# A change to a kernel

A Trainium2 kernel in raw Bass. Each change is traced through the code before it is run; then its result is given, and at the end why.

## The inputs

From the reference program:

~~~python
kernel_name = 'mk_flamingo_gated_d4_seqx_r8_3b4ec9'
~~~

The reference program's inputs, by name, type and shape:

~~~text
x: float32 [4, 512, 128]
ctx_1024: float32 [4, 77, 128]
mask_Bx1xSxS2_ff0: float32 [4, 1, 512, 77]
mask_1x1xSxS2_ik1: int32 [1, 1, 512, 77]
mask_Bx1x1xS2_fk0: float32 [4, 1, 1, 77]
g_xattn: float32 [4]
g_ffn: float32 [4]
L0_xattn_Wq: float32 [128, 128]
L0_xattn_bq: float32 [128]
L0_xattn_Wk: float32 [128, 128]
L0_xattn_bk: float32 [128]
L0_xattn_Wv: float32 [128, 128]
L0_xattn_bv: float32 [128]
L0_xattn_Wo: float32 [128, 128]
L0_xattn_bo: float32 [128]
L0_ffn_w_gate: float32 [352, 128]
L0_ffn_w_up: float32 [352, 128]
L0_ffn_w_down: float32 [128, 352]
L1_xattn_wo_w: float32 [128, 128]
L1_xattn_wo_b: float32 [128]
L1_ffn_router_w: float32 [8, 128]
L1_ffn_router_b: float32 [8]
L1_ffn_w1: float32 [8, 128, 512]
L1_ffn_b1: float32 [8, 512]
L1_ffn_w2: float32 [8, 512, 128]
L1_ffn_b2: float32 [8, 128]
L1_ffn_gamma: float32 [128]
L1_ffn_beta: float32 [128]
L2_xattn_Wq: float32 [8, 8]
L2_xattn_Wk: float32 [8, 8]
L2_xattn_Wv: float32 [8, 8]
L2_xattn_Wo: float32 [128, 128]
L2_xattn_bo: float32 [128]
L2_ffn_weight: float32 [128, 128]
L2_ffn_bias: float32 [128]
L3_xattn_WQ: float32 [128, 128]
L3_xattn_WK: float32 [128, 128]
L3_xattn_WV: float32 [128, 128]
L3_xattn_WO: float32 [128, 128]
L3_ffn_router_w: float32 [16, 128]
L3_ffn_bias: float32 [16]
L3_ffn_gate_w: float32 [16, 128, 128]
L3_ffn_up_w: float32 [16, 128, 128]
L3_ffn_down_w: float32 [16, 128, 128]
L3_ffn_sh_gate_w: float32 [128, 256]
L3_ffn_sh_up_w: float32 [128, 256]
L3_ffn_sh_down_w: float32 [256, 128]
~~~

## The kernel

This version passes the check below. Parts that the changes do not touch are left out, as marked.

~~~python
from contextlib import ExitStack
import numpy as np
import concourse.bass as bass
from concourse import mybir
F32 = mybir.dt.float32
F32R = mybir.dt.float32r
BF16 = mybir.dt.bfloat16
I32 = mybir.dt.int32
ALU = mybir.AluOpType
ACT = mybir.ActivationFunctionType
AX_X = mybir.AxisListType.X
B, S, D = 4, 512, 128
# ... lines 13 to 17 left out
L = 4
N = L * B
# ... lines 20 to 80 left out
def program(nc, a, out):
    with ExitStack() as ctx:
# ... lines 83 to 107 left out
        with ExitStack() as lent:
            vs = lent.enter_context(nc.sbuf_tensor("vs", [K, N, D], F32))
# ... lines 110 to 203 left out
        q_parts = nc.dram_tensor("q_parts", [N, 2, P, S], F32, kind="Internal").ap()
        k_parts = nc.dram_tensor("k_parts", [N, 2, P, GK], F32, kind="Internal").ap()
# ... lines 206 to 214 left out
        dve_chain, act_chain, pool_chain = sem("dve_chain"), sem("act_chain"), sem("pool_chain")
# ... lines 216 to 220 left out
        km_ready, m1_taken, m3_scaled, m3_rows, moe_split, moe_lo = [sem(n) for n in (
            "km_ready", "m1_taken", "m3_scaled", "m3_rows", "moe_split", "moe_lo")]
# ... lines 223 to 226 left out
        s_ps, max_done, m_split, mT_ps, mT_ready, st_ps, exp_done, pv_done, o_out, oT_ps, att_done, \
            attT_ps, attT_ready, y_ps, y_done = [sem(n) for n in (
                "s_ps", "max_done", "m_split", "mT_ps", "mT_ready", "st_ps", "exp_done", "pv_done", "o_out",
# ... lines 230 to 276 left out
        def tail_bank(n, h): return 4 if n == B - 1 else 7 if n == N - 1 and h == 1 else 3
# ... lines 278 to 306 left out
        def _(sp):
# ... lines 308 to 331 left out
            def values_in(n):
                if n >= 3:
                    sp.wait_ge(pv_done, NV * (n - 2))
                sp.wait_ge(v_out[n // B], 16 * len(RUNS))
                sp.dma_start(VN[:, n % 3, :, :].rearrange("p c d -> p (c d)"), v_parts[n // B, :, n % B]).then_inc(vn_in[n % 3], 16)
            def queries_in(n):
                if n >= 2:
                    sp.wait_ge(q_hi, n + 1)
                    sp.dma_start(q_parts[n, 0], hiT[:, n % 2, :].bitcast(F32)).then_inc(q_hi_out[n % 2], 16)
                    sp.wait_ge(q_lo, n + 1)
                    sp.dma_start(q_parts[n, 1], loT[:, n % 2, :].bitcast(F32)).then_inc(q_lo_out[n % 2], 16)
                if n >= 3:
                    sp.wait_ge(st_ps, NCH * (n - 2))
                for part in range(3):
                    if part % 2 == 0:
                        sp.wait_ge((q_hi_out, q_lo_out)[part // 2][n % 2], 16 * (n // 2 + 1))
                    sp.dma_start(QG[32 * part:32 * part + 32, n % 3, :, :].bitcast(F32),
                                 q_parts[n, part // 2].rearrange("(g r) q -> r g q", g=G)).then_inc(qg_in[n % 3], 16)
            def store(b):
                sp.wait_ge(x_final, b + 1)
                sp.dma_start(out[b].rearrange("(t p) d -> p t d", p=P),
                             x[:, b * TPB:(b + 1) * TPB, :]).then_inc(stored, 16)
            def next_mask(i):
                if i >= 1:
                    sp.wait_ge(m1_taken, i)
                if i == 0:
                    sp.dma_start(m1s[:, 0:GK], a["rep"]).then_inc(ld_m1, 16)
                elif i <= B:
                    sp.dma_start(m1s[0:K, :], a["m1T"][i - 1]).then_inc(ld_m1, 16)
                else:
                    sp.dma_start(m1s[0:K, :].bitcast(I32), a["m2T"]).then_inc(ld_m1, 16)
            sp.wait_ge(const_set, 3)
            next_mask(0)
            def key_constants(r, done):
                sp.dma_start(KG[96:P, r, :, :].rearrange("p g k -> p (g k)").bitcast(F32), kst).then_inc(done, 16)
            keys_out(0)
            sp.wait_ge(ld_neg, 16)
            key_constants(0, neg_first)
            keys_out(1)
            keys_in(0)
            queries_in(0)
            key_constants(1, neg_in)
            key_constants(2, neg_in)
            keys_in(1)
            queries_in(1)
            ffn0_weights()
            maxima_in(sp, 0, (0, 1))
            values_in(0)
            values_in(1)
            keys_out(2)
            keys_in(2)
            values_in(2)
            def later_weights():
                sp.dma_start(m3f[:, :, :], a["m3"].partition_broadcast(P)).then_inc(ld_const, 16)
                sp.dma_start(repb[:, :], a["repb"]).then_inc(ld_const, 16)
                sp.dma_start(w1s[:, :], a["w1"]).then_inc(ld_ffn1, 16)
                sp.dma_start(w2s[:, :, :], a["w2"].rearrange("(c p) d -> p c d", p=P)).then_inc(ld_ffn1, 16)
                sp.dma_start(w8[:, :], a["w8"]).then_inc(ld_ffn1, 16)
            for l in range(L):
                for k in range(-2, B):
                    if k + 2 < B and l * B + k + 2 >= 2:
                        queries_in(l * B + k + 2)
                    if l == 0 and k in (-1, 1, 3):
# ... lines 395 to 400 stand in the diff
                        next_mask(4 + (k + 1) // 2)
                    if l == 2 and k == -1:
                        sp.wait_ge(f1_ps, B)
                        sp.dma_start(mst[:, :, :], a["moe_gate"]).then_inc(ld_moe, 16)
                        sp.dma_start(low[:, :, :], a["low"].partition_broadcast(P)).then_inc(ld_moe, 16)
                    if l == 2 and k == 1:
                        sp.wait_ge(moe_lo, 1)
                        sp.dma_start(mst[:, :, :], a["moe_up"]).then_inc(ld_moe, 16)
                    if k >= 0 and l * B + k + 3 < N:
                        keys_out(l * B + k + 3)
                        keys_in(l * B + k + 3)
                    if k == 0 and l + 1 < L:
# ... lines 413 to 419 stand in the diff
            def weights_in(b, e):
                k = b * NE + e
                if e == 0:
                    sp.wait_ge(cT_ready, b + 1)
                    sp.dma_start(c_parts[b].rearrange("e (t p) -> t e p", p=P), cT[:, b % 2, :]).then_inc(c_out[b], 16)
                    sp.wait_ge(c_out[b], 16)
                if k >= CRING:
                    sp.wait_ge(sc_done, k - CRING + 1)
                else:
                    sp.wait_ge(st_ps, NCH * N)
                sp.dma_start(cb[:, k % CRING, :], c_parts[b, e].partition_broadcast(P)).then_inc(cb_in[k % CRING], 16)
            for b in range(B):
                for e in range(NE):
                    weights_in(b, e)
                    if b >= 1 and e == 13:
                        store(b - 1)
            store(B - 1)
            sp.wait_ge(stored, 16 * B)
        @block.gpsimd
        def _(pool):
            link = linker(pool, pool_chain)
            pool.memset(wst[:, 0:2, 2, :], 0.0).then_inc(const_set, 1)
            pool.memset(m1s[:, :], 0.0).then_inc(const_set, 1)
            pool.memset(PT[:, :, :], 0.0).then_inc(const_set, 1)
            pool.wait_ge(const_set, 3)
            pool.memset(QG[96:P, 2, :, :].bitcast(F32), 1.0).then_inc(const_set, 1)
            pool.wait_ge(const_set, 4)
            def key_rows(n):
                l, b = n // B, n % B
                pool.wait_ge(k_lo, l + 1)
                if n >= 2:
                    pool.wait_ge(k_out[n % 2], 32 * (n // 2))
                for dst, src in ((kmH, kcH), (kmL, kcL)):
                    last = pool.tensor_tensor(
                        dst[:, n % 2, :].rearrange("p (h k) -> p h k", k=K),
                        src[:, l, b * K:(b + 1) * K].bitcast(F32).unsqueeze(1).to_broadcast([P, HG, K]),
                        groupsel[:, :].unsqueeze(2).to_broadcast([P, HG, K]), ALU.mult)
                last.then_inc(km_ready, 1)
            def split_maxima(n):
                pool.wait_ge(max_done, 4 * TPB * (n + 1))
                if n >= 1:
                    pool.wait_ge(mT_ps, n)
                m = mraw[:, n % 2, :, :].rearrange("p i (g h) -> p g h i", h=HG)
                link(pool.tensor_copy(mhl[:, :, 0, :, :].bitcast(F32R), m))
                pool.tensor_tensor(mhl[:, :, 1, :, :].bitcast(F32R), m, mhl[:, :, 0, :, :], ALU.subtract).then_inc(m_split, 1)
            def mask_parts(i):
                pool.wait_ge(ld_m1, 16 * (i + 1))
                if i == 0:
                    pool.tensor_copy(rep[:, :], m1s[:, 0:GK]).then_inc(m1_taken, 1)
                elif i <= B:
                    hi, lo = m1_of(i - 1)
                    link(pool.tensor_copy(hi[:, (i - 1) % 2, :], m1s[:, :]))
                    pool.tensor_tensor(lo[:, (i - 1) % 2, :], m1s[:, :], hi[:, (i - 1) % 2, :].bitcast(F32), ALU.subtract).then_inc(m1_taken, 1)
                else:
                    pool.tensor_scalar(m2T[:, :], m1s[:, :].bitcast(I32), 0.0, -1e20, ALU.is_equal, ALU.mult).then_inc(m1_taken, 1)
            def last_masks():
                pool.wait_ge(ld_const, 48)
                link(pool.tensor_scalar(m3f[:, :, :], m3f[:, :, :], -1e9 / SCALE[3], None, ALU.mult))
                link(pool.tensor_copy(m3h[:, :, :], m3f[:, :, :]))
                link(pool.tensor_scalar(m3h[:, :, :], m3h[:, :, :].bitcast(F32), pick[:, 0:1], None, ALU.mult))
                pool.tensor_tensor(m3f[:, :, :], m3f[:, :, :], m3h[:, :, :].bitcast(F32), ALU.subtract).then_inc(m3_scaled, 1)
                pool.wait_ge(m3_scaled, 1)
            def mask_rows(n):
# ... lines 483 to 489 stand in the diff
            def split_experts(hi, lo, n):
                pool.wait_ge(ld_moe, 16 * (2 + n))
                pool.tensor_copy(hi[:, :, :], mst[:, :, :]).then_inc(moe_split, 1)
                pool.wait_ge(moe_split, n + 1)
                pool.tensor_tensor(lo[:, :, :], mst[:, :, :], hi[:, :, :].bitcast(F32),
                                   ALU.subtract).then_inc(moe_lo, 1)
            def split_down(j):
                if j == 0:
                    pool.wait_ge(ld_down, 16)
                    pool.wait_ge(km_ready, N)
                s = slice(6 * j, 6 * j + 6)
                pool.tensor_copy(dwH[:, s, :], dwS[:, s, :]).then_inc(dw_hi, 1)
                pool.wait_ge(dw_hi, j + 1)
                pool.tensor_tensor(dwL[:, s, :], dwS[:, s, :], dwH[:, s, :].bitcast(F32), ALU.subtract).then_inc(dw_lo, 1)
            ln_count, shifts = [0], [0]
            def refine(m, nb=1):
                b = m[1]
                s = slice(b * TPB, (b + nb) * TPB)
                v, t, y = nhv[:, s], nt[:, s], rs[:, s]
                ln_count[0] += nb
                pool.wait_ge(stats_ready, LN_ORDER.index(m) + nb)
                for step in range(3):
                    link(pool.tensor_tensor(t, v, y, ALU.mult))
                    link(pool.tensor_tensor(t, t, y, ALU.mult))
                    link(pool.tensor_scalar(t, t, 1.5, None, ALU.add))
                    ins = pool.tensor_tensor(y, y, t, ALU.mult)
                    if step < 2:
                        link(ins)
                ins.then_inc(rstd_ready, nb)
            def refine_third(m, step):
                s = slice(m[1] * TPB, (m[1] + 1) * TPB)
                v, t, y = nhv[:, s], nt[:, s], rs[:, s]
                if step == 0:
                    pool.wait_ge(stats_ready, LN_ORDER.index(m) + 1)
                link(pool.tensor_tensor(t, v, y, ALU.mult))
                link(pool.tensor_tensor(t, t, y, ALU.mult))
                link(pool.tensor_scalar(t, t, 1.5, None, ALU.add))
                ins = pool.tensor_tensor(y, y, t, ALU.mult)
                if step < 2:
                    link(ins)
                else:
                    ins.then_inc(rstd_ready, 1)
            def shift(m):
                b = m[1]
                s = slice(b * TPB, (b + 1) * TPB)
                shifts[0] += 1
                pool.wait_ge(rstd_ready, BY_POOL.index(m) + 1)
                link(pool.tensor_tensor(nsh[:, s], mv[:, s, 0], rs[:, s], ALU.mult))
                pool.tensor_scalar(nsh[:, s], nsh[:, s], -1.0, None, ALU.mult).then_inc(nsh_ready, 1)
            def work_of(j):
                v, nb = job_of(j)
                w = [qw[:, i, 0:nb * 16].rearrange("p (b e) -> p b e", e=16) for i in range(2)]
                s = [qs2[:, j % 2, i, 0:nb].unsqueeze(2).to_broadcast([P, nb, 16]) for i in range(2)]
                return v, w, s
            def quantise_begun(j):
                v, w, s = work_of(j)
                pool.wait_ge(z_scales, j + 1)
                if j >= 1:
                    wait_job(pool, j - 1)
                pool.tensor_tensor(w[0], v, s[1], ALU.mult).then_inc(z_scaled, 1)
            def quantise_ended(j):
                v, w, s = work_of(j)
                pool.wait_ge(z_steps, j + 1)
                link(pool.tensor_tensor(w[0], w[0], w[1], ALU.add))
                link(pool.tensor_tensor(w[0], w[0], w[1], ALU.subtract))
                pool.tensor_tensor(v, w[0], s[0], ALU.mult).then_inc(wq_ready if j < 3 else xq_done, 1)
            def multiply(j):
                h = fh[:, j % 3, :, :].rearrange("p t (n e) -> p (t n) e", e=16)
                v = qh[:, j % 2, 0, :].rearrange("p (n e) -> p n e", e=16)
                pool.wait_ge(hq_scaled, j + 1)
                pool.tensor_tensor(h, v, hscale[:, j % 3, :].unsqueeze(2).to_broadcast([P, 44, 16]),
                                   ALU.mult).then_inc(hq_done, 1)
            pool.wait_ge(ld_const, 16)
            key_rows(0)
            for w in range(3):
                last = pool.tensor_tensor(
                    l2w[:, w, :].rearrange("p (h e) -> p h e", e=DH),
                    l2rep[:, w:w + 1, :].to_broadcast([P, H, DH]),
                    headsel[:, :].unsqueeze(2).to_broadcast([P, H, DH]), ALU.mult)
            last.then_inc(l2w_ready, 1)
            key_rows(1)
            refine((0, 2), 2)
            pool.wait_ge(ld_ident, 16)
            pool.tensor_copy(identb[:, :], ident[:, :]).then_inc(const_set, 1)
            key_rows(2)
# ... lines 575 to 594 stand in the diff
                        multiply(0)
                    if l == 2 and k == -1:
                        refine((5, 2))
                        shift((5, 2))
# ... lines 599 to 606 stand in the diff
                        last_masks()
                    if l == 2 and k == 0:
                        split_experts(gH, gL, 0)
                    if l == 2 and k == 1:
                        split_experts(uH, uL, 1)
                    if k >= 1 and (l in (0, 1) or k < B):
# ... lines 613 to 620 stand in the diff
                    for j in range(1, T // 2):
                        multiply(j)
                    refine((2, 2))
                    shift((2, 2))
                if l == 1:
                    for m in LN_ORDER[4 * B:6 * B]:
                        if m not in OWN and m not in ((5, 2), (5, B - 1)):
                            refine(m)
                            shift(m)
                if l == 2:
                    for b in (1, 2):
                        refine((7, b))
                        shift((7, b))
                if l == 3:
                    for n, (b, e) in enumerate(STEPS):
                        if e < NE:
                            k = b * NE + e
                            pool.wait_ge(s3_done, n + 1)
                            pool.wait_ge(cb_in[k % CRING], 16 * (k // CRING + 1))
                            pool.tensor_tensor(sg[:, n % 3, :], sg[:, n % 3, :], cb[:, k % CRING, :], ALU.mult).then_inc(sc_done, 1)
                        if n in ROOT_AT:
                            refine_third((8, B - 1), ROOT_AT[n])
                        if n == SHIFT_AT:
                            shift((8, B - 1))
        @block.scalar
        def _(act):
            link = linker(act, act_chain)
            act.dma_start(cst[:, :], a["cst"]).then_inc(ld_const, 16)
            act.dma_start(ident[:, :], a["ident"]).then_inc(ld_ident, 16)
            def kv_out(l):
                act.wait_ge(kv_ps, 2 * l + 1)
                act.activation(kcH[:, l, :], ps[:, 4 + l % 2, 0:B * K], ACT.Identity,
                               bias=bk[:, l:l + 1]).then_inc(k_hi, 1)
                act.wait_ge(kv_ps, 2 * l + 2)
                dst = vs[:, l * B:(l + 1) * B, :]
                act.activation(dst, ps[0:K, 6 + l % 2, :].rearrange("p (b d) -> p b d", b=B), ACT.Identity).then_inc(v_evac, 1)
            act.wait_ge(ld_const, 16)
            act.activation(tg[:, :], gates, ACT.Tanh).then_inc(tg_ready, 1)
            kv_out(0)
            act.dma_start(rows[:, :, :], a["rows"].partition_broadcast(P)).then_inc(ld_rows, 16)
            act.dma_start(v_parts[0], a["vn"].unsqueeze(1).to_broadcast([P, B, NV * VC])).then_inc(v_fill[0], 16)
            kv_out(1)
            def xT_out(t, b):
                act.wait_ge(xT_ps, nT(t, b) + 1)
                act.activation(xnT[:, b, :], ps[:, 6, :], ACT.Identity).then_inc(xT_ready, 1)
            def normalise_out(m):
                act.wait_ge(shift_of(m), shift_count(m))
                for i in range(m[1] * TPB, (m[1] + 1) * TPB):
                    ins = act.activation(xn[:, i, :], x[:, i, :], ACT.Identity, bias=nsh[:, i:i + 1], scale=rs[:, i:i + 1])
                ins.then_inc(xn_ready, 1)
            def normalise_tile(m, i):
                if i == 0:
                    act.wait_ge(shift_of(m), shift_count(m))
                t = m[1] * TPB + i
                ins = act.activation(xn[:, t, :], x[:, t, :], ACT.Identity, bias=nsh[:, t:t + 1], scale=rs[:, t:t + 1])
                if i == TPB - 1:
                    ins.then_inc(xn_ready, 1)
            def sums_out(n, h):
                act.wait_ge(pv_done, 4 * (4 * n + 2 * h + 2))
                if n >= 1:
                    act.wait_ge(oT_ps, 2 * (n - 1) + h + 1)
                act.activation(o_sb[0:114, h, :], ps[0:114, 6 + h, :], ACT.Copy).then_inc(o_out, 1)
# ... lines 683 to 688 left out
            def input_high(b):
                act.wait_ge(xT_ready, nT(7, b) + 1)
                if b < 2:
                    act.wait_ge(q_hi_out[b], 8 * N)
                    act.wait_ge(q_lo_out[b], 8 * N)
# ... lines 694 to 880 left out
            def ffn3():
# ... lines 882 to 896 left out
                sums_out(N - 1, 1)
                for n in range(NS):
# ... lines 899 to 906 left out
                    if n == LATE_OUT:
                        attT_out(N - 1)
# ... lines 909 to 925 left out
        def _(dve):
# ... lines 927 to 937 left out
            def job_scales(j):
                v, nb = job_of(j)
                if j == 0:
                    dve.wait_ge(ld_ffn, 80)
                if j >= 2:
                    wait_job(dve, j - 2)
                if j >= 3:
                    dve.wait_ge(xn_ready, LN_OF[0] + j - 2)
                s = [qs2[:, j % 2, i, 0:nb] for i in range(2)]
                link(dve.tensor_reduce(s[0], v, AX_X, ALU.max, apply_absolute_value=True))
                quant_scales(s[0], s[1]).then_inc(z_scales, 1)
            def job_steps(j):
                nb = job_of(j)[1]
                w = [qw[:, i, 0:nb * 16] for i in range(2)]
                dve.wait_ge(z_scaled, j + 1)
                link(dve.tensor_scalar(w[1].bitcast(I32), w[0].bitcast(I32), EXP_BITS, None, ALU.bitwise_and))
                dve.tensor_scalar(w[1], w[1], 1.0, 1.5 * 2.0 ** 22, ALU.max, ALU.mult).then_inc(z_steps, 1)
# ... lines 955 to 1053 left out
            def late_residual():
                xs = x[:, (B - 1) * TPB:B * TPB, :]
                dve.wait_ge(y_ps, N)
                dve.scalar_tensor_tensor(out=xs, in0=ps[:, 7, :].rearrange("p (t d) -> p t d", d=D), scalar=tg[:, 3:4], in1=xs,
                                         op0=ALU.mult, op1=ALU.add).then_inc(y_done, 1)
                dve.wait_ge(y_done, N)
# ... lines 1060 to 1066 left out
            def route(b, part):
# ... lines 1068 to 1117 left out
            def input_low(b):
                hi, lo = in_of(b)
                dve.wait_ge(hi3_ready, b + 1)
                dve.tensor_tensor(lo, xnT[:, b, :], hi.bitcast(F32), ALU.subtract).then_inc(xlo_done, 1)
# ... lines 1122 to 1194 left out
                link(dve.tensor_reduce(hscale[:, j % 3, :], h.rearrange("p t (n e) -> p (t n) e", e=16), AX_X, ALU.max,
                                       apply_absolute_value=True))
            def scaled(j):
                v = fh[:, j % 3, :, :].rearrange("p t (n e) -> p (t n) e", e=16)
                w = [qh[:, j % 2, i, :].rearrange("p (b e) -> p b e", e=16) for i in range(2)]
                s = hscale[:, j % 3, :]
                link(dve.tensor_scalar(s, s, 1.0 / 6.0, 1e-12, ALU.mult, ALU.max))
                link(dve.reciprocal(qs[:, 1, :], s))
                if j >= 2:
                    dve.wait_ge(hq_done, j - 1)
                link(dve.scalar_tensor_tensor(out=w[0], in0=v, scalar=1.0 - 2.0 ** -22, in1=qs[:, 1, :].unsqueeze(2).to_broadcast([P, 44, 16]),
                                              op0=ALU.mult, op1=ALU.mult))
                dve.tensor_scalar(w[1].bitcast(I32), w[0].bitcast(I32), EXP_BITS, None, ALU.bitwise_and).then_inc(h_bits, 1)
            def rounded(j):
                w = [qh[:, j % 2, i, :] for i in range(2)]
                dve.wait_ge(h_steps, 2 * j + 2)
                link(dve.tensor_tensor(w[0], w[0], w[1], ALU.add))
                dve.tensor_tensor(w[0], w[0], w[1], ALU.subtract).then_inc(hq_scaled, 1)
                dve.wait_ge(hq_scaled, j + 1)
            def residual(b):
                xs = x[:, b * TPB:(b + 1) * TPB, :]
                dve.wait_ge(f0_ps, b + 1)
                dve.scalar_tensor_tensor(out=xs, in0=ps[:, 6 + b % 2, :].rearrange("p (t d) -> p t d", d=D),
                                         scalar=tg[:, 4:5], in1=xs, op0=ALU.mult, op1=ALU.add).then_inc(f0_done, 1)
                dve.wait_ge(f0_done, b + 1)
                next_input(1, b)
                refine_own((2, b))
            def attention(l):
                def q_rest(b):
                    n = l * B + b
                    dve.wait_ge(q_hi, n + 1)
                    if n >= 2:
                        dve.wait_ge(q_lo_out[n % 2], 16 * (n // 2))
                    dve.scalar_tensor_tensor(out=loT[:, n % 2, :], in0=ps[:, q_bank(l, b), :], scalar=bq[:, l:l + 1],
                                             in1=hiT[:, n % 2, :].bitcast(F32), op0=ALU.add,
                                             op1=ALU.subtract).then_inc(q_lo, 1)
                def maximum(b, i, g):
                    n = l * B + b
                    u = n * 4 * TPB + i * G + g
                    dve.wait_ge(s_ps, u + 1)
                    if i == 0 and g == 0 and n >= 2:
                        dve.wait_ge(m_split, n - 1)
                    dve.tensor_reduce(mraw[:, n % 2, i, g * HG:(g + 1) * HG],
                                      ps[:, u % 2, 0:GK].rearrange("p (h k) -> p h k", k=K), AX_X, ALU.max).then_inc(max_done, 1)
                def residual_read(b):
                    n = l * B + b
                    xs = x[:, b * TPB:(b + 1) * TPB, :]
                    y = ps[:, tail_bank(n, 1), :].rearrange("p (t d) -> p t d", d=D)
                    dve.wait_ge(y_ps, n + 1)
                    bo = rows[:, (R_BO0, R_BO1, R_BO2)[l], :].unsqueeze(1).to_broadcast([P, TPB, D])
                    dve.tensor_tensor(yb[:, :, :], y, bo, ALU.add).then_inc(y_done, 1)
                def residual(b):
                    n = l * B + b
                    xs = x[:, b * TPB:(b + 1) * TPB, :]
                    gate = tg[:, l:l + 1]
                    dve.wait_ge(y_done, n + 1)
                    if l == 1:
                        link(dve.tensor_scalar(yb[:, :, :], yb[:, :, :], 0.0, None, ALU.max))
                    link(dve.scalar_tensor_tensor(out=xs, in0=yb[:, :, :], scalar=gate, in1=xs, op0=ALU.mult, op1=ALU.add))
                    next_input(2 * l, b)
                def after(k, c):
                    if c == 6 and k - 2 >= 0 and l in (1, 2):
# ... lines 1257 to 1274 stand in the diff
                        link(dve.memset(magic[:, 1:2], 1.5 * 2.0 ** 22))
                        product(0)
                        scaled(0)
                    if c == 9 and k == 0 and l == 0:
                        normalise_batch(2 * l, 3)
                    if c == 9 and k == -1 and l == 0:
                        normalise_batch(2 * l, 2)
# ... lines 1282 to 1290 stand in the diff
                        quantise_weight8()
                def amax(b):
                    dve.wait_ge(xn_ready, LN_OF[4] + b + 1)
                    link(dve.tensor_reduce(am[:, 8 + b:9 + b], xn[:, b * TPB:(b + 1) * TPB, :].rearrange("p t d -> p (t d)"),
                                           AX_X, ALU.max, apply_absolute_value=True))
                if l >= 1:
                    (ffn0, ffn1, ffn2)[l - 1](q_rest, maximum)
                if l not in HEADS:
                    q_rest(0)
                if l == 0:
                    normalise_batch(0, 1)
                    keys_and_values(1)
                    for b in (2, 3):
                        dve.wait_ge(ld_x[b], 16)
                        statistics(x, b)
                    bias_values()
                    keys_and_values(2)
                    dve.wait_ge(v_evac, 3)
                    dve.memset(ps[:, 6, :], 0.0).then_inc(o_zero, 1)
                    keys_and_values(3)
                    dve.wait_ge(v_evac, L)
                    dve.memset(ps[:, 7, :], 0.0).then_inc(o_zero, 1)
                if l not in HEADS:
                    q_rest(1)
                if l == 2:
                    weight8_magnitude()
                for k in range(-1, B + (l < 3)):
                    for c in range(NCH):
                        for b, u in units_of(l, k, c):
                            maximum(b, u // G, u % G)
                            if l == 1 and k == -1:
                                piece_of_ffn0(B - 1, u)
                        if c == 3 and 0 <= k and k + 2 < B:
                            q_rest(k + 2)
                        if c == 3 and k >= 1:
                            normalise(l * B + k - 1, 1)
                        if c == 7 and k >= 1 and l < 3:
                            residual_read(k - 1)
                            residual(k - 1)
                        if c == 7 and k >= 1 and l == 3:
                            last_residual(k - 1)
                        after(k, c)
                    if 0 <= k < B:
                        normalise(l * B + k, 0)
                    if k == B and l in (1, 2):
                        if l == 2:
                            refine_own((6, B - 1))
                        normalise_batch(2 * l + 1, B - 1)
                        if l == 2:
                            amax(B - 1)
            def ffn0(q_rest, maximum):
                for j in range(1, T // 2):
                    product(j)
                    if j in (4, 6):
                        residual(j // 2 - 2)
                    if j == 1:
                        quantise_batch(2)
                    if j == 4:
                        quantise_batch(3)
                    scaled(j)
                    rounded(j - 1)
                    if j == 5:
# ... lines 1353 to 1437 left out
            def ffn3():
# ... lines 1439 to 1448 left out
                for n, (b, e) in enumerate(STEPS):
# ... lines 1450 to 1455 left out
                    if n == LATE_IN:
                        normalise(N - 1, 1)
# ... lines 1458 to 1463 left out
                    if n - 1 in INPUT_AT:
                        input_low(INPUT_AT[n - 1])
# ... lines 1466 to 1469 left out
                    for b1, p in ROUTE_AT.get(n, ()):
                        route(b1, p)
# ... lines 1472 to 1489 left out
        def _(pe):
# ... lines 1491 to 1553 left out
            def attention(l):
# ... lines 1555 to 1593 left out
                def turn_maxima(b):
                    n = l * B + b
                    pe.wait_ge(m_split, n + 1)
# ... lines 1597 to 1643 left out
                if l not in HEADS:
                    turn_input(0)
                    queries(0)
                    if l == 0:
                        keys_and_values(2)
                        pe.wait_ge(ld_w2, 16)
                    turn_input(1)
                    queries(1)
                if l == 0:
                    keys_and_values(3)
                    pe.wait_ge(k_lo, L)
                    pe.wait_ge(neg_first, 16)
                    pe.wait_ge(ones_set, 1)
                    pe.wait_ge(const_set, 5)
                    pe.wait_ge(o_zero, 2)
                for k in range(-1, B + (l < 3)):
                    if l == 1 and k == 0:
                        pe.wait_ge(f0_done, B)
                    if l == 2 and k == 0:
                        pe.wait_ge(f1_read, B)
                    if l == 3 and k == 0:
                        pe.wait_ge(f2_read, B)
                    for c in range(NCH):
                        if c == 0 and 0 <= k and k + 2 < B:
                            turn_input(k + 2)
                        for b, u in units_of(l, k, c):
                            scores(b, u // G, u % G)
                            if k == -1 and l != 1:
                                fill(1)
                        if c == 2 and 0 <= k and k + 2 < B:
                            queries(k + 2)
                        if 0 <= k < B:
                            turned_scores(k, c)
                        if c == 0 and k >= 1:
                            weighted_sums(k - 1, 1, 1)
                        if c in (5, 7, 11) and 0 <= k < B:
                            weighted_sums(k, c // 11, c // 7 % 2 * (c < 11))
                        if c == 2 and k >= 1:
                            turn_sums(l * B + k - 1, 1)
                        if c == 4 and k >= 1:
                            att_transposed(l * B + k - 1)
                        if c == 4 and k == 0 and l == 2:
                            pe.wait_ge(am_w_part, 1)
                            pe.transpose(ps[:, 3, 0:P], am[:, 1:2].to_broadcast([P, P]), ident[:, :]).then_inc(am_w_ps, 1)
                        if c == 7 and 0 <= k + 1 < B:
                            if k == -1 and l >= 2:
                                fill(3)
                            turn_maxima(k + 1)
                            if k == -1 and l >= 2:
                                fill(2)
                        if c == 1 and k == B - 1 and l == 0:
                            turn_ffn_weights()
                        if c == 5 and k == B and l == 0:
                            up(2)
                        if c == 6 and k >= 1:
                            project(l * B + k - 1)
                        if c == 7 and k == B and l == 0:
                            up(3)
                        if c == 6 and k == B - 1 and l == 0:
                            input_transposed(0)
                        if c in (8, 10) and k == B - 1 and l == 0:
                            up(c // 2 - 4)
# ... lines 1706 to 1712 stand in the diff
                                    pe.wait_ge(rt_sig, 1)
                                ffn_input(k - 2, 2)
                            if c == (11, 8)[k - 2]:
                                router(k - 2, 2)
                    if l == 3 and k == 3:
                        weighted_sums(3, 1, 1)
            def input_transposed(b):
                pe.wait_ge(xq_done, b + 1)
                if b == 0:
                    pe.wait_ge(wqT_ready, 1)
                else:
                    pe.wait_ge(xqT_ready, b)
                for i in range(TPB):
                    ins = pe.transpose(ps[:, xq_bank(b), i * P:(i + 1) * P], xn[:, b * TPB + i, :], ident[:, :])
                ins.then_inc(xqT_ps, 1)
            def up(i):
                b, q = i // TPB, slice(i % TPB * P, (i % TPB + 1) * P)
                pe.wait_ge(xqT_ready, b + 1)
                if i == 1:
                    pe.wait_ge(y_done, B - 1)
                if i >= 2:
                    pe.wait_ge(h_done, i // 2)
                pe.matmul(ps[:, i % 2, 0:FI], xnT[:, b, q], wqt[:, 0, :], start=True, stop=True)
                pe.matmul(ps[:, 2 + i % 2, 0:FI], xnT[:, b, q], wqt[:, 1, :], start=True, stop=True).then_inc(gu_ps, 1)
            def ffn0(turn_input, queries, scores):
                def turn(i):
                    pe.wait_ge(hq_done, i // 2 + 1)
                    if i == 0:
                        pe.wait_ge(y_done, B)
                    if i >= 1:
                        pe.wait_ge(hqT_ready, i)
                    for c, (f0, fw) in enumerate(FQ):
                        ins = pe.transpose(ps[0:fw, 4, c * P:(c + 1) * P], fh[:, i // 2 % 3, i % 2, f0:f0 + fw], ident[:, :])
                    ins.then_inc(hqT_ps, 1)
                def down(i):
                    b = i // TPB
                    pe.wait_ge(hqT_ready, i + 1)
                    if i % TPB == 0 and b >= 2:
                        pe.wait_ge(f0_done, b - 1)
                    for c, (f0, fw) in enumerate(FQ):
                        ins = pe.matmul(ps[:, 6 + b % 2, i % TPB * D:(i % TPB + 1) * D], hqT[0:fw, i % 2, c, :], wdT[0:fw, c, :],
                                        start=c == 0, stop=c == 2)
                    if i % TPB == TPB - 1:
                        ins.then_inc(f0_ps, 1)
                input_transposed(1)
                for j in range(2, T // 2):
                    for h in range(2):
                        up(2 * j + h)
                        if j >= 3:
                            turn(2 * j - 6 + h)
                    if j >= 3:
                        down(2 * j - 6)
                        down(2 * j - 5)
                    if j in (3, 5):
                        input_transposed((j + 1) // 2)
                    if j == 5:
                        pe.wait_ge(xqT_ready, B)
                    if j in (5, 7):
                        turn_input(j // 2 - 2)
                        queries(j // 2 - 2)
                turn(T - 6)
                turn(T - 5)
# ... lines 1775 to 1851 left out
            def ffn3():
                def gate_up(n, b, e):
                    pe.wait_ge(xlo_done, b + 1)
                    hi, lo = in_of(b)
                    if n == 0:
                        pe.wait_ge(moe_lo, 2)
                        pe.wait_ge(max_done, 4 * TPB * N)
                        pe.wait_ge(exp_done, NCH * N - 1)
                    if n == 1:
                        pe.wait_ge(rt_sig, 2)
                    if n == 2:
                        pe.wait_ge(att_done, 2 * N - 1)
# ... lines 1864 to 1874 left out
                def down(n, b, e):
                    pe.wait_ge(h_hi, n + 1)
                    pe.wait_ge(h_lo, n + 1)
                    if n == 0:
                        pe.wait_ge(dw_lo, 3)
                        pe.wait_ge(exp_done, NCH * N)
# ... lines 1881 to 1901 left out
                for n in range(NS + DLAG):
                    if n < NS:
                        gate_up(n, *STEPS[n])
                    if n == LATE_IN:
                        turn_sums(N - 1, 1)
                    if n == LATE_OUT:
                        att_transposed(N - 1)
                    if n == LATE_Y:
                        project(N - 1)
                    if n in INPUT_AT:
                        if INPUT_AT[n] == 2:
                            pe.wait_ge(y_done, N)
# ... lines 1914 to 2001 left out
~~~

## The check

Each version is built for the chip and then run in the instruction-level simulator with its race detector on. The run must end, and the outputs must be finite and agree with the reference within bounds. A version can fail by a data race, a semaphore race, a deadlock, NaN or inf, wrong values, a read of memory that it has not written, or a refusal by the build. The simulator fills memory that was never written with NaN and refuses most reads of bytes that still belong to an earlier tile. The race detector takes semaphore waits and drains, with what follows from them, as order. Queue order serves between TensorE's matmuls and transposes, except in the row-tile case below; on another engine it does not order a compute instruction's write after an earlier compute instruction's read, whatever the distance. It also counts as data races, when nothing orders them, two engines on one PSUM bank and 32-partition quadrant, reads included; two matmuls from different row tiles of one tiling mode into one bank and quadrant; and two Pool instructions in which different Q7 cores both read or both write the same 16 partitions, the cores being counted from each operand's start partition. A wait on an engine's compute instruction covers its earlier compute instructions. Most reads of SBUF or PSUM bytes last written under another tensor's name are refused, padding included.

## Change 1, to the kernel above

~~~diff
--- before.py
+++ after.py
@@ -395,6 +395,8 @@
                         next_mask((k + 3) // 2)
                     if 0 <= k + 1 < B and l * B + k + 1 > 0:
                         maxima_in(sp, l * B + k + 1, range(G))
+                    if l == 0 and k == 2:
+                        values_in(B)
                     if l == 0 and k == 1:
                         later_weights()
                     if l == 1 and k in (-1, 1):
@@ -413,7 +415,7 @@
                         sp.dma_start(v_parts[l + 1], a["vn"].unsqueeze(1).to_broadcast([P, B, NV * VC])).then_inc(v_fill[l + 1], 16)
                     if k == 1 and l + 1 < L:
                         values_out(sp, l + 1)
-                    if k >= 0 and l * B + k + 3 < N:
+                    if k >= 0 and l * B + k + 3 < N and (l, k) != (0, 1):
                         values_in(l * B + k + 3)
                     if l == 3 and k == 0:
                         sp.dma_start(dwS[:, :, :], a["moe_down"]).then_inc(ld_down, 16)
@@ -483,7 +485,7 @@
                 pool.wait_ge(st_ps, NCH * (n - 2))
                 pool.wait_ge(rstd_ready, ln_count[0])
                 pool.wait_ge(nsh_ready, shifts[0])
-                pool.wait_ge(m_split, n - 1)
+                pool.wait_ge(m_split, max(n - 1, 3 * B))
                 pool.tensor_copy(KG[96:98, n % 3, :, :].rearrange("p g (h k) -> p (g h) k", k=K),
                                  m3f[96:98, n % B, :].unsqueeze(1).to_broadcast([2, H, K])).then_inc(m3_rows, 1)
                 pool.wait_ge(m3_rows, n - 3 * B + 1)
@@ -575,20 +577,19 @@
             for l in range(L):
                 for k in range(-2, B + 1):
                     n = l * B + k
-                    if l == 0 and k == 1:
-                        quantise_begun(2)
-                        quantise_ended(2)
+                    if l == 2 and k == 2:
+                        split_maxima(n + 1)
                     if 0 <= k < B and n + 2 < N and n + 2 >= 3 * B:
                         mask_rows(n + 2)
                     if 0 <= k < B and n + 3 < N:
                         key_rows(n + 3)
-                    if 0 <= k + 1 < B:
+                    if 0 <= k + 1 < B and (l, k) != (2, 2):
                         split_maxima(n + 1)
                     if l == 0 and k == 0:
                         for j in range(2):
                             quantise_begun(j)
                             quantise_ended(j)
-                    if l == 0 and k in (2, 3):
+                    if l == 0 and k in (1, 2, 3):
                         quantise_begun(k + 1)
                         quantise_ended(k + 1)
                     if l == 0 and k == B:
@@ -599,8 +600,6 @@
                     if l >= 1 and k == -1:
                         refine((2 * l + (l > 1), B - 1))
                         shift((2 * l + (l > 1), B - 1))
-                    if l == 0 and k in (-1, 1, 3):
-                        mask_parts((k + 1) // 2)
                     if l == 1 and k in (-1, 0, 2):
                         mask_parts((3, 4, 0, 5)[k + 1])
                     if l == 1 and k == 1:
@@ -613,8 +612,10 @@
                         refine((2 * l + (l > 1) + 1, k - 1))
                         if l == 0:
                             shift((1, k - 1))
-                        if l == 3 and k == 3:
-                            shift((8, 2))
+                    if l == 0 and k in (-1, 1, 3):
+                        mask_parts((k + 1) // 2)
+                    if l == 3 and k == 3:
+                        shift((8, 2))
                     if l == 3 and 1 <= k <= 3:
                         split_down(k - 1)
                 if l == 0:
@@ -1257,18 +1258,19 @@
                         normalise_batch(2 * l + 1, k - 2)
                         if l == 2:
                             amax(k - 2)
-                    if c == 2 and k - 2 >= 0 and l == 3:
+                    if c == k and k - 2 >= 0 and l == 3:
                         normalise_batch(7, k - 2)
                     if k == 3 and l == 3:
                         if c == 0:
                             scores_out(slice(0, TPB))
-                        if c >= 1:
+                        if c == 3:
+                            route(0, 1)
+                            input_low(0)
+                        if c >= 1 and c != 2:
                             route(0, c - 1)
-                        if c == 2:
-                            input_low(0)
                         if c == 9:
                             input_low(1)
-                    if c in (4, 7) and l == 0 and k in (2, 3):
+                    if c in (4, 7) and l == 0 and k in (1, 2, 3):
                         (job_scales if c == 4 else job_steps)(k + 1)
                     if c == 3 and l == 0 and k == B:
                         link(dve.memset(magic[:, 0:1], -1.5 * 2.0 ** 22))
@@ -1282,9 +1284,8 @@
                     if l == 0 and (k, c) in ((0, 5), (0, 7), (0, 10)):
                         if c > 5:
                             job_steps((c - 7) // 3)
-                        job_scales((c - 4) // 3)
-                    if l == 0 and (k, c) == (1, 2):
-                        job_steps(2)
+                        if c < 10:
+                            job_scales((c - 4) // 3)
                     if c == 6 and l == 2 and k == 0:
                         weight8_maximum()
                     if c == 8 and l == 2 and k == 1:
@@ -1706,7 +1707,7 @@
                         if c == 11 and 0 <= k < B:
                             turn_sums(l * B + k, 0)
                         if l == 3 and k in (2, 3):
-                            if c == (9, 4)[k - 2]:
+                            if c == (9, 5)[k - 2]:
                                 if k == 2:
                                     pe.wait_ge(mT_ready, N)
                                 else:
~~~

### Trace

1. The hunks, in order.
- SP, added: `values_in(B)` at l=0, k=2, after `maxima_in` (VN slot 1, `pv_done`, `v_out[1]`, `vn_in[1]`).
- SP, removed: the same `values_in(4)` from the end of (0, 1).
- `mask_rows`: the `m_split` wait becomes `max(n - 1, 12)` (`KG[96:98]`, `m3f`).
- Pool loop: `split_maxima(11)` moves ahead of `mask_rows(12)`; job 2 moves behind `split_maxima(2)` (`qw`, `qs2`, `z_scales`, `z_scaled`, `z_steps`, `wq_ready`).
- Pool: `mask_parts(0..2)` leaves its old place (`m1s`, `ld_m1`, `m1_taken`).
- Pool: it returns behind `refine` and `shift`; `shift((8, 2))` is dedented.
- DVE, l=3: `normalise_batch(7, 1)`, `route(0, 1)` and `input_low(0)` move from c=2 to c=3; job 2 joins the (4, 7) pattern at k=1.
- DVE: the old `job_scales(2)` at (0, 10) and `job_steps(2)` at (1, 2) go.
- PE: `ffn_input(1, 2)` moves from c=4 to c=5, with its `rt_sig` wait.
No new names, shapes or operands appear.

2. `values_in(4)`. It keeps `wait_ge(pv_done, NV * 2)` and `wait_ge(v_out[1], ...)`. `values_out(sp, 1)` is issued at k=1, earlier in the queue. The order of calls stays 3 (k=0), 4 (early k=2), 5 (late k=2), in slots 0, 1, 2. Can the wait block its own supply? The last sum of batch 1 is `weighted_sums(1, 1, 1)` at PE k=2, c=0. Before it PE needs `queries_in(3)`, `keys_in(3)` and `maxima_in(2)`, all issued by SP k=1. Only `maxima_in(3)` loses the `pv_done` wait ahead of it, since `queries_in` is skipped at k=2 (k+2 = 4). The body of `maxima_in` is left out. `queries_in(3)` has already waited `st_ps` for `NCH * 1` on QG slot 0.

3. `mask_rows` and the Q7 cores. Its operands start at partition 96, so by the check's count core 0 serves partitions that core 6 serves in full-height instructions. Every earlier Pool instruction must be covered by a wait. The Trainium skill, GPSIMD Engine Reference, states that consecutive Pool instructions are no barrier between cores.
- `mask_rows(12)` at (2, 2): the last Pool instruction before it is now the subtract of `split_maxima(11)`, the 12th increment of `m_split`. The wait is max(11, 12) = 12, which covers it and all earlier ones.
- `mask_rows(13)` at (2, 3): since `m_split` 12, Pool issued `mask_rows(12)`, `key_rows(13)` and `refine((6, 1))`. `key_rows(13)` used to be covered by `m_split` 12 and no longer is. Is it now bare? `refine((6, 1))` follows it (k=2 ≥ 1, k < B), raises `ln_count`, and ends in `then_inc(rstd_ready, nb)`. `pool.wait_ge(rstd_ready, ln_count[0])` waits for that instruction, which covers `key_rows(13)`.
- `mask_rows(14)` and `(15)`: max gives 13 and 14, the old values.
- Later instructions stand behind `wait_ge(m3_rows, n - 3 * B + 1)`.

4. The earlier `split_maxima(11)`. It waits for `max_done` = 4·4·12 = 192 and `mT_ps` 11. Those come from the scores of batch 11 (KG slot 2) and `turn_maxima` of batch 10. Neither needs `mask_rows(12)` (slot 0) or `key_rows(13)`. The increments of `m_split` stay in order 10, 11, 12, each once, so no cycle forms.

5. Job 2. DVE order: scales 0 at (0, 5), steps 0 and scales 1 at (0, 7), steps 1 at (0, 10), scales 2 at (1, 4), steps 2 at (1, 7), then jobs 3 and 4. Each count still rises once per job.
- `qs2` slot 0 is rewritten after `wait_job(dve, 0)`.
- `qw[0]` is rewritten after `wait_job(pool, 1)`. `qw[1]` is rewritten after `z_scaled` 3, which follows that wait.
- Cycle? `job_steps(2)` needs `quantise_begun(2)`, behind `key_rows(4)` and `split_maxima(2)`. The latter needs `max_done` 48. `units_of` is left out, but PE runs `turn_maxima(2)` at c=7 after `scores` of that c and waits `m_split` 3, so every unit of batch 2 lies at c ≤ 7. DVE issues `maximum` before `after(k, c)`.
- At c=7 `residual_read(0)` waits `y_ps` 1 from `project(0)` at PE c=6, which has no need of job 2.
- `turn_ffn_weights` stands at PE k=3, c=1, two trips later; its waits are left out.

6. `mask_parts` and SP. `next_mask(2)` at SP k=1 waits `m1_taken` 2, which now comes after job 2, `refine((1, 0))` and `shift((1, 0))`. These need DVE (1, 7) and so PE up to (1, 7). SP supplies for that, among other things, `queries_in(2)` and `maxima_in(1)` at k=0, and keys and values 0 to 2 in the prologue. All precede the blocked line; `maxima_in(2)` behind it serves PE k=2. At k=3, `next_mask(3)` waits `m1_taken` 3, behind job 4 and `refine((1, 2))`, which need `project(2)` at PE (3, 6). `maxima_in(3)` and `values_in(3)` were issued at k=2 and k=0. `m1s` stays fenced by `ld_m1` = 16(i+1) and `m1_taken`. At k=-1 the printed lines put nothing for l=0 between the two places. `shift((8, 2))` still directly follows `refine((8, 2))`.

7. DVE at l=3. `c == k` gives c=2 for k=2, unchanged, and c=3 for k=3; the loop ends at k=3. New order at k=3: `route(0, 0)` at c=1, then at c=3 `normalise(14, 1)`, `normalise_batch(7, 1)`, `route(0, 1)`, `input_low(0)`, `route(0, 2)`. The parts keep ascending order, each once. `normalise(14, 1)` pairs with `turn_sums(14, 1)` at PE c=2, ahead of `ffn_input`, so the swap makes no cycle. `input_low(0)` keeps `wait_ge(hi3_ready, 1)`. One doubt remains: `normalise(14, 1)` no longer separates parts 1 and 2. The body of `route` is left out, so whether part 1 ends in a link is not decided here.

8. PE `ffn_input(1, 2)`. It now follows `turned_scores(3, 5)` and `weighted_sums(3, 0, 0)`, and precedes `project(14)` at c=6 (`tail_bank` 3) and `router(1, 2)` at c=8. `wait_ge(rt_sig, 1)` moves with it. A later write keeps every wait that PE had already passed against earlier readers. A cycle would need ScalarE to wait for `xT_ps` ahead of an exponential that PE needs at c=5. The ScalarE schedule and the bank of `ffn_input` are left out.

9. Weighing. No printed line yields a certain fault. The possible ones rest on unseen lines: a same-engine race between route parts, then a ScalarE cycle around `ffn_input`, then `maxima_in(3)`. The riskiest visible access is `mask_rows` on partitions 96 and 97. It is closed by `wait_ge(m_split, max(n - 1, 3 * B))` for n=12 and by the `rstd_ready` wait for n=13. The version is expected to pass.

Verdict before the run: it passes the check (chance of passing: 80 in 100).

### Result

The version passed the check.

## Why change 1 passed

A near version failed with a data race:

~~~text
RaceCondition: Serialization hazard (Pool instruction with Q7 core 6 reading SBUF partitions 96-111 then Pool instruction with Q7 core 0 reading SBUF partitions 96-111): the earlier instruction is Pool instruction #349 and engine Pool is only synchronized with Pool instructions through #348 when the current instruction issues; two Q7 cores both reading, or both writing, the same 16 SBUF partitions at the same time can corrupt data and hang the Pool engine (seen on trn2 hardware). Make the Pool engine wait for the earlier instruction's completion before it issues the current one.
Earlier instruction:
[cut]
~~~

From that version to this one:

~~~diff
--- before.py
+++ after.py
@@ -486,5 +486,5 @@
                 pool.wait_ge(rstd_ready, ln_count[0])
                 pool.wait_ge(nsh_ready, shifts[0])
-                pool.wait_ge(m_split, n - 1)
+                pool.wait_ge(m_split, max(n - 1, 3 * B))
                 pool.tensor_copy(KG[96:98, n % 3, :, :].rearrange("p g (h k) -> p (g h) k", k=K),
                                  m3f[96:98, n % B, :].unsqueeze(1).to_broadcast([2, H, K])).then_inc(m3_rows, 1)
@@ -615,7 +615,6 @@
                     if l == 0 and k in (-1, 1, 3):
                         mask_parts((k + 1) // 2)
-                    if k >= 1 and (l in (0, 1) or k < B):
-                        if l == 3 and k == 3:
-                            shift((8, 2))
+                    if l == 3 and k == 3:
+                        shift((8, 2))
                     if l == 3 and 1 <= k <= 3:
                         split_down(k - 1)
~~~

The weak place is `mask_rows(12)` at l=2, k=2. Its copy reads `m3f[96:98, ...]` and writes `KG[96:98, ...]`. Q7 cores count from the operand's start partition, so core 0 serves partitions 96-111, which core 6 serves in an instruction starting at partition 0. The rule comes from the message and the check: two Pool instructions whose different cores both read, or both write, the same 16 partitions need a wait on the earlier one's completion.

In the original kernel `split_maxima(11)` came after `mask_rows(12)`. There `wait_ge(m_split, n - 1)` = 11 covered `split_maxima(10)`, and the `rstd_ready` wait covered everything through `refine((6, 0))`. The change moves `split_maxima(11)` directly ahead. Its closing subtract gives the 12th increment of `m_split`.

The near version kept `n - 1`, so it waited for 11 and left that subtract uncovered. The message fits: synchronized through #348, not #349. The message names no tensors, but the diff fixes the pair. Its second hunk changes nothing, since `k >= 1 and k < B` holds at l=3, k=3, and its first changes the wait only at n=12. So #349 is the subtract, #348 the linked `tensor_copy` before it, and the current instruction the copy in `mask_rows(12)`.

`pool.wait_ge(m_split, max(n - 1, 3 * B))` asks for 12 at n=12 and keeps 12, 13, 14 for n=13, 14, 15. At n=13, `key_rows(13)` is covered by the `rstd_ready` wait on `refine((6, 1))`. This version on a chip: not run.

The trace in hindsight. Step 3 decided it: it counted the subtract of `split_maxima(11)` as the 12th increment and matched it to max(11, 12) = 12, the line the near version lacked.

Several steps rested on left-out lines: step 2 on `maxima_in`; steps 4 and 5 on `TPB` = 4 (192, 48); step 5 on `units_of`, `wait_job` and `turn_ffn_weights`; step 6 on what `refine` waits for through `LN_ORDER`; step 7 on `route`; step 8 on `ffn_input` and the ScalarE schedule. The pass settles the three open doubts for the simulator: no race between route parts 1 and 2, no cycle around `ffn_input(1, 2)`, and no race at `maxima_in(3)`.

To carry over. When Pool instructions are reordered around one whose operand starts at a partition other than 0, find the Pool instruction that now stands last before it on each trip and recount that its waits reach that instruction's increment.
